# A change to a kernel

A Trainium2 kernel in raw Bass. Each change is traced through the code before it is run; then its result is given, and at the end why.

## The inputs

From the reference program:

~~~python
kernel_name = 'mk_decoder_preln_d2_seqx_r8_04e0b0'
~~~

The reference program's inputs, by name, type and shape:

~~~text
x: float32 [1, 1024, 128]
ctx_768: float32 [1, 6404, 96]
mask_BxS2_bf1: bool [1, 6404]
L0_attn_qkv_w: float32 [384, 128]
L0_attn_q_norm_w: float32 [128]
L0_attn_k_norm_w: float32 [128]
L0_attn_lr_proj_w: float32 [12, 128]
L0_attn_lr_proj_b: float32 [12]
L0_attn_w0: float32 [4, 64, 32]
L0_attn_w1: float32 [4, 32, 64]
L0_attn_w2: float32 [4, 64, 32]
L0_xattn_Wq: float32 [128, 128]
L0_xattn_bq: float32 [128]
L0_xattn_Wk: float32 [96, 128]
L0_xattn_bk: float32 [128]
L0_xattn_Wv: float32 [96, 128]
L0_xattn_bv: float32 [128]
L0_xattn_Wo: float32 [128, 128]
L0_xattn_bo: float32 [128]
L0_ffn_router_w: float32 [160, 128]
L0_ffn_expert_bias: float32 [160]
L0_ffn_w_gate: float32 [160, 64, 128]
L0_ffn_w_down: float32 [160, 128, 64]
L0_ffn_w_gate_shared: float32 [64, 128]
L0_ffn_w_down_shared: float32 [128, 64]
L1_attn_in_proj_w: float32 [128, 512]
L1_attn_conv_w: float32 [256, 4]
L1_attn_conv_b: float32 [256]
L1_attn_x_proj_w: float32 [256, 40]
L1_attn_dt_proj_w: float32 [8, 256]
L1_attn_dt_proj_b: float32 [256]
L1_attn_A_log: float32 [256, 16]
L1_attn_D: float32 [256]
L1_attn_out_proj_w: float32 [256, 128]
L1_attn_ln_g: float32 [128]
L1_attn_ln_b: float32 [128]
L1_xattn_g_norm: float32 [128]
L1_xattn_Wq: float32 [128, 512]
L1_xattn_Wkv: float32 [96, 1024]
L1_xattn_null_kv: float32 [2, 64]
L1_xattn_q_scale: float32 [64]
L1_xattn_k_scale: float32 [64]
L1_xattn_Wo: float32 [512, 128]
L1_xattn_g_out: float32 [128]
L1_ffn_router_gate: float32 [8, 128]
L1_ffn_w_gate: float32 [8, 512, 128]
L1_ffn_router_up: float32 [8, 128]
L1_ffn_w_up: float32 [8, 512, 128]
L1_ffn_router_down: float32 [8, 512]
L1_ffn_w_down: float32 [8, 128, 512]
~~~

## The kernel

This version passes the check below. Parts that the changes do not touch are left out, as marked.

~~~python
import numpy as np
import concourse.bass as bass
from concourse import mybir
from contextlib import ExitStack
P = 128
TOKENS = 1024
TILES = TOKENS // P
D = 128
HALF = TOKENS // 2
F32 = mybir.dt.float32
BF16 = mybir.dt.bfloat16
FP16 = mybir.dt.float16
# ... lines 13 to 19 left out
        self.engine, self.semaphore, self.count, self.turn = engine, semaphore, 0, 0
# ... lines 21 to 71 left out
    hg, cols = u // 2, slice(HALF * (u % 2), HALF * (u % 2) + HALF)
# ... lines 73 to 101 left out
def opening_stage(nc, k, d):
    with ExitStack() as ctx:
        sb = lambda name, shape, dt=F32: ctx.enter_context(nc.sbuf_tensor("a_" + name, shape, dt))
        ps = lambda name, shape: ctx.enter_context(nc.psum_tensor("a_" + name, shape, F32))
        sem = lambda name: k.semaphore("a_" + name)
# ... lines 107 to 122 left out
        k1_full = [sb(f"k1_full{s}", [P, 4, 256]) for s in range(2)]
        k1_high = [sb(f"k1_high{s}", [P, 4, 256], FP16) for s in range(2)]
        qkv_w = sb("qkv_w", [P, 396])
        norm_w = sb("norm_w", [P, 256])
        lr_b = sb("lr_b", [P, 12])
        fast = sb("fast", [P, 3, DHID])
        fast_bd = sb("fast_bd", [P, 3, 256])
        w1t_bd = sb("w1t_bd", [P, 2, 64])
        block_mask = sb("block_mask", [P, P])
        stats, moments = sb("stats", [P, TILES, 6]), sb("moments", [P, TILES, 2])
        var, rstd = sb("var", [P, TILES]), sb("rstd", [P, TILES])
        xn, xnT = sb("xn", [P, TILES, D]), sb("xnT", [P, TOKENS])
        qkv = sb("qkv", [P, TILES, 396])
        sq = sb("sq", [P, TILES, 2, P])
        ms, rms = sb("ms", [P, 16]), sb("rms", [P, 16])
        hs, hn = sb("hs", [P, 64]), sb("hn", [P, 64])
        qk = sb("qk", [P, TILES, 2, P])
        lz, la, le, lu, ll, lrate = [sb(n, [P, TILES, 12]) for n in ("lz", "la", "le", "lu", "ll", "lrate")]
        kl0 = xn
        kl2 = xnT[:].rearrange("p (t f) -> p t f", t=TILES)
        vl1 = sq[:, :, 0, :]
        qT, kT, vT = sb("qT", [P, TOKENS]), sb("kT", [P, TOKENS]), sb("vT", [P, TOKENS])
        sig, sigq, hbm, sg, hid, dhb = [sb(n, [P, 512]) for n in ("sig", "sigq", "hbm", "sg", "hid", "dhb")]
        t1, t2, t3, dgt, dgb = [sb(n, [P, 512]) for n in ("t1", "t2", "t3", "dgt", "dgb")]
        gq, inner = sb("gq", [P, 512]), sb("inner", [P, 512])
        grad, gsq = sb("grad", [P, 3, DHID]), sb("gsq", [P, 3, DHID])
        gsum, gn, gr = sb("gsum", [P, 3]), sb("gn", [P, 3]), sb("gr", [P, 3])
        X, XT = sb("X", [P, 3, DHID]), sb("XT", [DHID, 3, P])
        A, bA, M = sb("A", [P, 3, P]), sb("bA", [P, 3, P]), sb("M", [P, 3, P])
        aI = sb("aI", [P, ROUNDS, P])
        wsq, wn, wr, wnew, ninit = [sb(n, [P, 3, DHID]) for n in ("wsq", "wn", "wr", "wnew", "ninit")]
        half, mhalf, table = sb("half", [P, 3]), sb("mhalf", [P, 16]), sb("table", [P, 1])
        wq0, bq0, bq4, bo0 = sb("wq0", [P, P]), sb("bq0", [P, 1]), sb("bq4", [P, 1]), sb("bo0", [P, P])
        qf, qr = qT, kT
        q_parts = sb("q_parts", [P, 3, TOKENS], BF16)
        psK, psV, psT = ps("K", [P, 2, 512]), ps("V", [P, 512]), ps("T", [P, 4, P])
        B = [ps(f"b{i}", [P, 512]) for i in range(4)]
# ... lines 160 to 171 stand in the diff
        to_sqrt, from_sqrt = sem("to_sqrt"), sem("from_sqrt")
        s_xn, s_xT, s_tr = sem("xn"), sem("xT"), sem("tr")
        s_proj, s_evac = sem("proj"), sem("evac")
        s_abs, s_exp, s_u, s_ln = sem("abs"), sem("exp"), sem("u"), sem("ln")
        s_sq, s_qk, s_tr3, s_T3 = sem("sq"), sem("qk"), sem("tr3"), sem("T3")
        s_fwd, s_qfwd, s_sig, s_sigq = sem("fwd"), sem("qfwd"), sem("sig"), sem("sigq")
        s_inner, s_o, s_od = sem("inner"), sem("o"), sem("od")
        s_grads, s_dX, s_grad2 = sem("grads"), sem("dX"), sem("grad2")
        s_gsum, s_gtot, s_X, s_XT0 = sem("gsum"), sem("gtot"), sem("X"), sem("XT0")
        s_XTs, s_Xs = sem("XTs"), sem("Xs")
        s_A, s_Asb, s_A2, s_M, s_XTp, s_Xp = sem("A"), sem("Asb"), sem("A2"), sem("M"), sem("XTp"), sem("Xp")
        s_wsq, s_wtot, s_wnew, s_wT, s_fast = sem("wsq"), sem("wtot"), sem("wnew"), sem("wT"), sem("fast")
        s_q, s_qf, q_split, q_dram, zeroed = [sem(n) for n in ("q", "qf", "q_split", "q_dram", "zeroed")]
        patched, k1_last = k.patched, k.k1_last
        LOADS_C, LOADS = 8, 11
        CONSTS = 8
        INVERT_AT = {at: slice(1664 * b, 1664 * b + 1664) for b, at in enumerate((0, 6, 19, 32))}
        REST = slice(INVERT_AT[0].stop, KVP)
        KV_CHUNKS = KVT // 2
        TICKS = KVT + 3
        UPDATES = CHUNKS - 1
        def need(e, semaphore, count):
            if count > 0:
                e.wait_ge(semaphore, count)
        with nc.Block() as block:
            @block.sync
            def _(sp):
                sp.dma_start(k.x[:], d.x[0].rearrange("(t p) f -> p t f", p=P)).then_inc(x_loaded, 16)
                for dst, src in ((wk0[:], d.wk0), (wv0[0:CTX, :], d.wv0[0:CTX, :]), (wv0[CTX:, :], d.wv0[CTX:, :]),
                                 (wkv1[0:CTX, :], d.wkv1[0:CTX, :]), (wkv1[CTX:, :], d.wkv1[CTX:, :])):
                    sp.dma_start(dst, src).then_inc(load_c, 16)
                sp.dma_start(real[CTX:CTX + 1, :], d.real_keys.unsqueeze(0)).then_inc(got_real, 16)
                sp.dma_start(real[0:CTX, INVERT_AT[0]], d.real_keys[INVERT_AT[0]].partition_broadcast(CTX))\
                    .then_inc(spread_real, 16)
                for s in range(3):
                    sp.dma_start(ctx_in[s][0:CTX, :], d.ctxT[:, 256 * s:256 * s + 256]).then_inc(got_ctx[s], 16)
                for dst, src in ((ident[:], d.ident), (k.mhalf[:], d.mhalf), (bk0[:], d.bk0)):
                    sp.dma_start(dst, src).then_inc(load_c, 16)
                for dst, src in ((qkv_w[:], d.qkv_w), (fast[:], d.fast), (block_mask[:], d.block_mask),
                                 (lr_b[:], d.lr_b.partition_broadcast(P)), (null_v[:], d.null_v),
                                 (norm_w[:], d.qk_norm_w.partition_broadcast(P)), (fast_bd[:], d.fast_bd),
                                 (w1t_bd[:], d.w1t_bd), (wq0[:], d.x0_wq), (bq0[:], d.x0_bq),
                                 (bo0[:], d.x0_bo.partition_broadcast(P))):
                    sp.dma_start(dst, src).then_inc(load, 16)
                sp.dma_start(real[0:CTX, REST], d.real_keys[REST].partition_broadcast(CTX)).then_inc(spread_rest, 16)
                for row in (80, 112):
                    for head in range(2):
# ... lines 219 to 225 stand in the diff
                near, first_keys = slice(0, 2), slice(0, FIRST_KEYS)
                for n in range(KV_CHUNKS):
                    s = n % 2
                    sp.wait_ge(v1_done, 2 * n + 2)
                    sp.dma_start(d.v1_dram[:, 2 * n:2 * n + 2, :], v1_out[s][:]).then_inc(st_v1[s], 16)
                    sp.wait_ge(first_mm, 2 * n + 2)
                    if n + 3 < KV_CHUNKS:
                        sp.dma_start(ctx_in[n % 3][0:CTX, :], d.ctxT[:, 256 * (n + 3):256 * (n + 3) + 256])\
                            .then_inc(got_ctx[n % 3], 16)
                    sp.wait_ge(v0_done, 2 * n + 2)
                    sp.dma_start(d.v0_dram[:, 2 * n:2 * n + 2, :], v0_out[s][:]).then_inc(st_v0[s], 16)
                    if n == KV_CHUNKS - 1:
                        store_k1(n - 1)
                        sp.wait_ge(q_split, 1)
                        sp.dma_start(d.q0_dram[0:64, :, 0:HALF], q_parts[0:64, :, 0:HALF]).then_inc(q_dram, 16)
                    sp.wait_ge(k0_split, 2 * n + 2)
                    if n == FIRST_KEYS // 256:
                        for st in st_k0:
                            sp.wait_ge(st, 16 * (n // 2))
                    sp.dma_start(d.k0_dram[:, :, 256 * n:256 * n + 256], k0_parts[s][:]).then_inc(st_k0[s], 16)
                    if 0 < n < KV_CHUNKS - 1:
                        store_k1(n - 1)
                    b = n - FIRST_KEYS // 256
                    if 0 <= b < len(K_ROWS):
                        load_key_rows(sp, d, k.ks0, near, first_keys, *K_ROWS[b], k.keys_first)
                    if b == len(K_ROWS):
                        load_key_ones(sp, d, k.ks0, first_keys, k.keys_first)
                sp.wait_ge(q_split, 2)
                sp.dma_start(d.q0_dram[64:P, :, 0:HALF], q_parts[64:P, :, 0:HALF]).then_inc(k.q_rest, 16)
                sp.dma_start(d.q0_dram[:, :, HALF:TOKENS], q_parts[:, :, HALF:TOKENS]).then_inc(k.q_rest, 16)
                sp.wait_ge(q_dram, 16)
                load_queries(sp, k, d, 0, 0, k.q_first)
                for st in (st_v0, st_v1):
                    for s in range(2):
# ... lines 260 to 266 left out
                for s in range(2):
                    sp.wait_ge(st_k0[s], 16 * (KV_CHUNKS // 2))
                    sp.wait_ge(st_k1[s], 32 * (KV_CHUNKS // 2 - s))
            @block.gpsimd
            def _(e):
# ... lines 272 to 278 left out
                def context():
                    for tick in range(TICKS):
# ... lines 281 to 283 left out
                        if 0 <= t < KVT:
                            part = lambda i: k0_parts[t // 2 % 2][:, i, P * (t % 2):P * (t % 2) + P]
                            e.wait_ge(k0_done, t + 1)
                            finish(G.tensor_tensor(kr[:], kf[:], part(0), ALU.subtract), split)
                            finish(G.tensor_tensor(part(1), kr[:], zeros[:, 0:P], ALU.add), split)
                            finish(G.tensor_tensor(kf[:], kr[:], part(1), ALU.subtract), split)
                            finish(G.tensor_tensor(part(2), kf[:], zeros[:, 0:P], ALU.add), k0_split)
                        yield
                        if tick < KVT:
                            e.wait_ge(summed, tick + 1)
                            need(e, kn_done, tick)
                            finish(G.tensor_tensor(kroot[:], ksum[:], mhalf[:, 0:8], ALU.pow), rooted)
# ... lines 296 to 316 left out
                    fill(label)
                for c in range(UPDATES):
                    for label in ("fwd", "hid", "dX", "gtot"):
                        fill(label)
                    power(gr[:], gn[:], half[:])
                    fill("pow")
                    fill("X")
                    for r in range(ROUNDS):
                        for label in ("A", "A2", "Xn"):
                            fill(label)
                    for label in ("wtot", "root", "wT"):
                        fill(label)
                fill("last0")
                fill("last1")
                power(rstd[:], var[:], mhalf[:, 0:8])
                for label in ("q_stats", "q_norm", "q_tr", "q_split"):
                    fill(label)
                fill.rest()
            @block.scalar
            def _(e):
                ACTIVATE = nc.scalar.activation
                def invert(tick):
                    row = real[CTX:CTX + 1, INVERT_AT[tick]]
                    ACTIVATE(row, row, ACT.Copy, scale=-1.0, bias=1.0).then_inc(inverted, 1)
                def context():
                    e.wait_ge(got_real, 16)
                    invert(0)
                    e.wait_ge(load_c, 16 * LOADS_C)
                    e.wait_ge(consts, CONSTS + 2)
                    for tick in range(TICKS):
                        if tick and tick in INVERT_AT:
                            invert(tick)
                        t = tick - 3
                        if 0 <= t < KVT:
# ... lines 351 to 357 stand in the diff
                            s, j = t // 2 % 2, t % 2
                            e.wait_ge(first_mm, t + 1)
                            need(e, k0_split, t)
                            need(e, st_k0[s], 16 * (t // 4))
                            ACTIVATE(kf[:], psV[:, 0:P], ACT.Identity, bias=bk0[:])
                            ACTIVATE(k0_parts[s][:, 0, P * j:P * j + P], psV[:, 0:P], ACT.Identity, bias=bk0[:])\
                                .then_inc(k0_done, 1)
                            need(e, st_v0[s], 16 * (t // 4))
                            ACTIVATE(v0_out[s][:, j, :].rearrange("p (h f) -> p h f", f=32)[:, :, 0:16],
                                     psV[:, P:2 * P].rearrange("p (h f) -> p h f", f=16), ACT.Copy).then_inc(v0_done, 1)
                        yield
                        t = tick
                        if t < KVT:
                            e.wait_ge(k1_mm, t + 1)
                            need(e, summed, t)
                            ACTIVATE(ksq[:], psK[:, t % 2, :], ACT.Square).then_inc(squared, 1)
                        yield
                        if t < KVT:
                            s, j = t // 2 % 2, t % 2
                            e.wait_ge(v1_mm, t + 1)
                            need(e, st_v1[s], 16 * (t // 4))
                            ACTIVATE(v1_out[s][:, j, :], psV[:], ACT.Copy).then_inc(v1_done, 1)
                        yield
                fill = Filler(context())
                fill("stats")
                for j in range(2):
                    e.wait_ge(s_tr, j + 1)
                    ACTIVATE(xnT[:, 512 * j:512 * j + 512], B[j][:], ACT.Copy).then_inc(s_xT, 1)
                fill("xn")
                for t in range(TILES):
                    e.wait_ge(s_proj, t + 1)
                    ACTIVATE(qkv[:, t, :], B[(t + 2) % 4][:, 0:396], ACT.Copy).then_inc(s_evac, 1)
                    if t in (3, 7):
                        fill("proj0" if t == 3 else "proj1")
# ... lines 392 to 414 left out
                def query_gates(c, p):
                    e.wait_ge(s_qfwd, 2 * c + p + 1)
                    need(e, s_inner, 2 * c + p)
                    ACTIVATE(sigq[:, 256 * p:256 * p + 256], B[3][:, 0:256], ACT.Sigmoid).then_inc(s_sigq, 1)
                for c in range(UPDATES):
                    e.wait_ge(s_fwd, 3 * c + 1)
                    need(e, s_grads, 3 * c)
# ... lines 422 to 463 left out
                    e.wait_ge(s_q, j + 1)
                    cols = slice(512 * j, 512 * j + 512)
                    ACTIVATE(qf[:, cols], B[j + 2][:], ACT.Identity, bias=bq4[:], scale=0.25)
                    ACTIVATE(q_parts[:, 0, cols], B[j + 2][:], ACT.Identity, bias=bq4[:], scale=0.25).then_inc(s_qf, 1)
                fill("q_tr")
                fill("q_split")
                fill.rest()
                e.wait_ge(q_dram, 16)
                load_queries(e, k, d, 0, 1, k.q_first)
            @block.tensor
            def _(e):
                T = nc.tensor
                def context():
                    e.wait_ge(load_c, 16 * LOADS_C)
                    e.wait_ge(consts, CONSTS)
                    for tick in range(TICKS):
                        t = tick - 1
                        if 0 <= t < KVT:
                            e.wait_ge(v1_done, t + 1)
                            rows = ctx_in[t // 2 % 3][:, P * (t % 2):P * (t % 2) + P]
                            T.matmul(psV[:, 0:P], wk0[:], rows[0:CTX, :], start=True, stop=True)
                            T.matmul(psV[:, P:2 * P], rows, wv0[:], start=True, stop=True).then_inc(first_mm, 1)
                        yield
                        t = tick
                        if t < KVT:
                            rows = ctx_real[t // 2 % 2][:, P * (t % 2):P * (t % 2) + P]
                            e.wait_ge(masked, t // 2 + 1)
                            need(e, kn_done, t - 1)
                            T.matmul(psK[:, t % 2, :], rows, wkv1[:, 0:512], start=True, stop=True).then_inc(k1_mm, 1)
                        yield
                        if t < KVT:
                            need(e, v0_done, t)
                            T.matmul(psV[:], rows, wkv1[:, 512:1024], start=True, stop=True).then_inc(v1_mm, 1)
                        yield
# ... lines 498 to 504 stand in the diff
                        yield
                fill = Filler(context())
                fill("stats")
                e.wait_ge(s_xn, 1)
                for j in range(2):
                    for t in range(4):
                        ins = T.transpose(B[j][:, P * t:P * t + P], xn[:, 4 * j + t, :], ident[:])
                    ins.then_inc(s_tr, 1)
                fill("xn")
                e.wait_ge(load, 16 * LOADS)
                for t in range(TILES):
                    e.wait_ge(s_xT, 1 if t < 3 else 2)
                    need(e, s_evac, t - 3)
                    T.matmul(B[(t + 2) % 4][:, 0:396], xnT[:, P * t:P * t + P], qkv_w[:],
                             start=True, stop=True).then_inc(s_proj, 1)
                    if t in (3, 7):
                        fill("proj0" if t == 3 else "proj1")
                def weight_totals(n):
                    e.wait_ge(s_wsq, n)
                    T.matmul(B[0][:, 0:192], block_mask[:], wsq[:].rearrange("p a b -> p (a b)"),
                             start=True, stop=True).then_inc(s_wtot, 1)
                e.wait_ge(s_evac, TILES)
                weight_totals(1)
                for label in ("sums", "ms", "qk", "hs"):
                    fill(label)
                e.wait_ge(s_qk, 2)
                e.wait_ge(to_sqrt, 1)
                for j in range(6):
                    need(e, s_T3, j - 3)
                    for t in range(4):
                        src = (qk[:, 4 * (j % 2) + t, 0, :], qk[:, 4 * (j % 2) + t, 1, :],
                               qkv[:, 4 * (j % 2) + t, 256:384])[j // 2]
                        ins = T.transpose(B[j % 4][:, P * t:P * t + P], src, ident[:])
                    ins.then_inc(s_tr3, 1)
# ... lines 539 to 541 left out
                def query_forward(c, p):
                    if p == 0:
                        need(e, s_od, c)
# ... lines 545 to 557 left out
                for c in range(UPDATES):
                    need(e, s_fast, c)
# ... lines 560 to 588 left out
                    for r in range(ROUNDS):
# ... lines 590 to 601 left out
                        need(e, s_Xs, n)
# ... lines 603 to 629 left out
                e.wait_ge(s_inner, 2 * UPDATES + 1)
                outputs(B[2])
                fill("last1")
                fill("q_stats")
                e.wait_ge(s_xn, 2)
                for j in range(2):
                    for t in range(4):
                        ins = T.transpose(B[j][:, P * t:P * t + P], xn[:, 4 * j + t, :], ident[:])
                    ins.then_inc(s_tr, 1)
                fill("q_norm")
                for j in range(2):
                    e.wait_ge(s_xT, j + 3)
                    T.matmul(B[j + 2][:], wq0[:], xnT[:, 512 * j:512 * j + 512], start=True, stop=True).then_inc(s_q, 1)
                fill("q_tr")
                fill("q_split")
                fill.rest()
            @block.vector
            def _(e):
                step = Steps(e, dve)
                V = nc.vector
                def context():
                    def mask_chunk(n):
                        if n == 6:
                            e.wait_ge(spread_rest, 16)
                        if n in (0, 6, 13, 19):
                            e.wait_ge(inverted, (0, 6, 13, 19).index(n) + 1)
                        e.wait_ge(got_ctx[n % 3], 16 * (n // 3 + 1))
                        need(e, v1_mm, 2 * n - 2)
                        V.tensor_tensor(ctx_real[n % 2][:], ctx_in[n % 3][:], real[:, 256 * n:256 * n + 256], ALU.mult)\
                            .then_inc(masked, 1)
                    e.wait_ge(consts, CONSTS)
                    e.wait_ge(spread_real, 16)
                    mask_chunk(0)
                    for tick in range(TICKS):
                        yield
# ... lines 665 to 673 stand in the diff
                            e.wait_ge(rooted, t + 1)
                            need(e, k1_tr, t - 1)
                            V.scalar_tensor_tensor(kn[:, t % 2, :].rearrange("p (h f) -> p h f", h=8),
                                                   kroot[:].unsqueeze(2).to_broadcast([P, 8, 64]), 1e12,
                                                   psK[:, t % 2, :].rearrange("p (h f) -> p h f", h=8),
                                                   ALU.min, ALU.mult).then_inc(kn_done, 1)
                        yield
                        t = tick
                        if t < KVT:
                            e.wait_ge(squared, t + 1)
                            need(e, rooted, t)
                            V.tensor_reduce(ksum[:], ksq[:].rearrange("p (h f) -> p h f", h=8), AX.X, ALU.add)\
                                .then_inc(summed, 1)
                            if t % 2 == 0 and t // 2 + 1 < KV_CHUNKS:
                                mask_chunk(t // 2 + 1)
                        yield
                fill = Filler(context())
                def weight_sums(n):
                    e.wait_ge(s_wtot, n)
                    V.tensor_copy(wn[:, 0, :], B[0][:, 0:64])
                    V.tensor_copy(wn[:, 2, :], B[0][:, 128:192])
                    step(V.tensor_reduce(gn[:, 0:1], wsq[:, 1, :], AX.X, ALU.add))
                    V.tensor_copy(wn[:, 1, :], gn[:, 0:1].to_broadcast([P, DHID])).then_inc(to_sqrt, 1)
                e.wait_ge(x_loaded, 16)
                norm_statistics(nc, step, x, stats, moments, 1e-5, var[:]).then_inc(to_pow, 1)
                fill("stats")
                e.wait_ge(from_pow, 1)
                norm_apply(nc, x, moments, rstd, xn).then_inc(s_xn, 1)
                fill("xn")
                e.wait_ge(load, 16 * LOADS)
                V.tensor_tensor(wsq[:], fast[:], fast[:], ALU.mult).then_inc(s_wsq, 1)
                for r, (a, _, _) in enumerate(NS_COEFFS):
                    V.tensor_scalar(aI[:, r, :], ident[:], a, None, ALU.mult)
                fill("proj0")
                fill("proj1")
# ... lines 709 to 758 left out
                def query_products(c, p):
# ... lines 760 to 762 left out
                    need(e, s_o, c)
# ... lines 764 to 875 left out
    bank = [i % 3 if i < n - 1 or i % 3 else 1 for i in range(n)]
# ... lines 877 to 881 left out
def xattn0_stage(nc, k, d):
    with ExitStack() as ctx:
        sb = lambda name, shape, dt=F32: ctx.enter_context(nc.sbuf_tensor("x_" + name, shape, dt))
        ps = lambda name, shape: ctx.enter_context(nc.psum_tensor("x_" + name, shape, F32))
        sem = lambda name: k.semaphore("x_" + name)
# ... lines 887 to 915 left out
        psE = ps("E", [P, 4, 512])
# ... lines 917 to 973 left out
        with nc.Block() as block:
# ... lines 975 to 1038 left out
            def _(e):
# ... lines 1040 to 1054 left out
                for n in range(3 * EARLY):
# ... lines 1056 to 1058 left out
                    nc.scalar.activation(copied[:, n % 4, :, :], psE[:, 2 * (n % 2):2 * (n % 2) + 2, 0:CHUNK0],
                                         ACT.Copy).then_inc(pre_copied, 1)
                for i in range(COPIED_LEAD):
                    n = 3 * EARLY + i
                    e.wait_ge(pre_mm, 2 * n + 2)
                    nc.scalar.activation(lead_max[:, i, :, :], psE[:, 2 * (n % 2):2 * (n % 2) + 2, 0:CHUNK0],
                                         ACT.Copy).then_inc(pre_copied, 1)
                put_maxima_in_rows(0, EARLY)
                def weights(u, t, g):
# ... lines 1068 to 1073 left out
                    nc.scalar.activation(probs[:, n % 2, 2 * g:2 * g + 2, :], psE[:, 2 * g:2 * g + 2, :],
# ... lines 1075 to 1102 left out
            def _(e):
# ... lines 1104 to 1118 left out
                def scores(u, t, g):
# ... lines 1120 to 1122 left out
                    for low in range(2):
                        for j in range(2):
                            r = slice(64 * j, 64 * j + 64)
                            ins = T.matmul(psE[:, 2 * g + j, :], key_tile(2 * (u // 2) + g, low, t)[r, :], qs[r, u, low, g, :],
# ... lines 1127 to 1185 left out
                for p in range(PAIRS):
# ... lines 1187 to 1190 left out
                    else:
# ... lines 1192 to 1194 left out
                        maximum(0, p, [psE[:, 2 * (n % 2) + j, 0:CHUNK0] for j in range(2)], pre_mm)
                e.wait_ge(load, 16 * LOADS)
                e.wait_ge(q_stack, 32 * (UNITS - 1) * len(QS_ROWS))
                for p in range(COPIED_LEAD):
                    n = 3 * EARLY + p
                    e.wait_ge(pre_copied, n - 1)
                    maximum(1, p, [psE[:, 2 * (n % 2) + j, 0:CHUNK0] for j in range(2)], pre_mm)
# ... lines 1202 to 1381 left out
        sem = lambda name: k.semaphore("f_" + name)
# ... lines 1383 to 1673 left out
def mamba_stage(nc, k, d):
    with ExitStack() as ctx:
        sb = lambda name, shape, dt=F32: ctx.enter_context(nc.sbuf_tensor("ssm_" + name, shape, dt))
        sem = lambda name: k.semaphore("ssm_" + name)
# ... lines 1678 to 1701 left out
        names = ("load load_in load_sel consts dve to_pow from_pow scaled_in bias_mm biased xn tr xT xz copied conv_done "
                 "silu_done dbc_mm dbc_done c_stored dt_mm z_done neg exped one lned inved soft driver a_exp "
                 "a_done b_mm decayed driven scanned was_read y_mm y_all gated out_mm added").split()
        S = {n: sem(n) for n in names}
# ... lines 1706 to 1941 left out
    V = nc.vector
# ... lines 1943 to 1952 left out
def xattn1_stage(nc, k, d):
    with ExitStack() as ctx:
        sb = lambda name, shape, dt=F32: ctx.enter_context(nc.sbuf_tensor("y_" + name, shape, dt))
        ps = lambda name, shape: ctx.enter_context(nc.psum_tensor("y_" + name, shape, F32))
        sem = lambda name: k.semaphore("y_" + name)
# ... lines 1958 to 1960 left out
        q_full, q_high = sb("q_full", [P, 4, TOKENS]), sb("q_high", [P, 4, TOKENS], FP16)
# ... lines 1962 to 1967 left out
        qscale, kscale, g_norm = sb("qscale", [P, 1]), sb("kscale", [P, 1]), sb("g_norm", [P, 1])
# ... lines 1969 to 1986 left out
        psE = ps("E", [P, 4, 512])
# ... lines 1988 to 1990 left out
        names = ("load consts dve to_pow from_pow xn tr xT wq_done q_mm squared summed rooted q_done q_tr q_full_done "
                 "q_high_done q_done_rest inverted_q scored exped pv max_mm max_done spare_mm spare_copied merged "
                 "summed_v m_ready m_tr m_row m_placed "
                 "o_mm o_copied s_mm inverted on_done y_mm y_done").split()
        S = {n: sem(n) for n in names}
# ... lines 1996 to 2026 left out
        def early_place(q):
            return psO_pair[:] if q == 3 else psE[:, 2 * q - 2:2 * q, :]
        def lead_place(c, q):
            slot = (SPARES * c + q - 1) % 2
            return psE[:, 2 * slot:2 * slot + 2, :]
        def head_rows(j):
            return slice(DH1 * j, DH1 * j + DH1)
        with nc.Block() as block:
            @block.sync
            def _(sp):
                column = lambda v: v.rearrange("(f o) -> f o", o=1)
                for dst, src in ((g_norm[:], column(d.x1_g)), (wq[:], d.x1_wq), (wo[:], d.x1_wo),
                                 (qscale[0:DH1, :], column(d.x1_qs)), (qscale[DH1:P, :], column(d.x1_qs)),
# ... lines 2040 to 2043 left out
                def load_keys(pair, at, n):
                    slot = pair % 2
                    for dst, src in ((keys_high, d.k1_high), (keys, d.k1_dram)):
# ... lines 2047 to 2096 left out
            def _(e):
                A = nc.scalar.activation
                A(qroot[:, 0:1], ident[:, 0:1], ACT.Sqrt).then_inc(S["rooted"], 1)
                for j in range(2):
                    e.wait_ge(S["tr"], j + 1)
                    A(xnT[:, 512 * j:512 * j + 512], psE[:, j, :], ACT.Copy).then_inc(S["xT"], 1)
                for t in range(TILES):
                    e.wait_ge(S["q_mm"], t + 1)
                    A(q_sb[:, t, :], psE[:, (t + 2) % 4, :], ACT.Copy)
                    if t >= 2:
                        e.wait_ge(S["summed"], t - 1)
                    A(qsq[:, t % 2, :], psE[:, (t + 2) % 4, :], ACT.Square).then_inc(S["squared"], 1)
                e.wait_ge(S["summed"], TILES)
                e.wait_ge(S["rooted"], 1)
                A(qroot[:], qsum[:], ACT.Sqrt).then_inc(S["rooted"], 1)
                for g in range(4):
                    e.wait_ge(S["q_tr"], g + 1)
                    A(q_full[:, g, :], psE[:, 2 * (g % 2):2 * (g % 2) + 2, :].rearrange("p a b -> p (a b)"),
                      ACT.Copy, scale=qscale[:, 0:1]).then_inc(S["q_full_done"], 1)
# ... lines 2116 to 2144 left out
                for u in range(UNITS):
                    def body(c):
                        for i in range(TILES_IN_TURN):
                            if not left_out(c, i):
# ... lines 2149 to 2152 left out
                                A(probs[:, i, :], psE[:, 2 * (i % 2):2 * (i % 2) + 2, :].rearrange("p a b -> p (a b)"),
                                  ACT.Exp, bias=mask_bias[:, c * TILES_IN_TURN + i:c * TILES_IN_TURN + i + 1])\
                                    .then_inc(S["exped"], ends(c, i))
                            if c == 0 and i == 1 and u:
                                copy_output(u - 1)
                            if i == 0 and not (u == 0 and c == 0):
                                copy_spare(*before(u, c), 3)
                            if i >= 2:
                                copy_spare(*ahead(u, c), i - 1)
                            if c == KEY_TURNS - 1 and i == 1 and u + 1 < UNITS:
                                put_maxima_in_rows(u + 1)
                    def copy_output(u):
                        e.wait_ge(S["o_mm"], u + 1)
                        if u:
                            e.wait_ge(S["y_mm"], u)
                        A(o_sb, psO[u % 2], ACT.Copy).then_inc(S["o_copied"], 1)
                    for c in range(KEY_TURNS):
                        body(c)
                copy_output(UNITS - 1)
            @block.tensor
            def _(e):
                T = nc.tensor
                for j in range(2):
                    e.wait_ge(S["xn"], j + 1)
                    for t in range(4):
                        ins = T.transpose(psE[:, j, P * t:P * t + P], xn[:, 4 * j + t, :], ident[:])
                    ins.then_inc(S["tr"], 1)
                e.wait_ge(S["load"], 16 * LOADS)
                e.wait_ge(S["wq_done"], 1)
                for t in range(TILES):
                    e.wait_ge(S["xT"], 1 if t in (0, 2, 3) else 2)
                    if t >= 4:
                        e.wait_ge(S["squared"], t - 3)
                    T.matmul(psE[:, (t + 2) % 4, :], xnT[:, P * t:P * t + P], wq[:], start=True, stop=True)\
                        .then_inc(S["q_mm"], 1)
                for g in range(4):
                    if g:
                        e.wait_ge(S["q_done_rest"], g)
                    else:
                        e.wait_ge(S["q_done"], 1)
                    if g >= 2:
                        e.wait_ge(S["q_high_done"], g - 1)
                    for t in range(TILES):
                        ins = T.transpose(psE[:, 2 * (g % 2) + t // 4, P * (t % 4):P * (t % 4) + P],
                                          q_sb[:, t, P * g:P * g + P], ident[:])
                    ins.then_inc(S["q_tr"], 1)
                e.wait_ge(S["q_high_done"], 4)
                def maximum(u, c, q, out, done):
                    q0 = HALF * (u % 2) + P * q
                    for j in range(2):
                        r = head_rows(j)
                        ins = T.matmul(out[:, j, 0:width(c)], q_high[r, u // 2, q0:q0 + P],
                                       keys_high[r, u // 2 % 2, c * 512:c * 512 + width(c)], start=True, stop=True)
                    ins.then_inc(done, 1)
                def earliest(u, c):
                    e.wait_ge(S["max_done"], number(u, c) + MAX0)
                    maximum(u, c, 0, psM, S["max_mm"])
                def early_spare(c, q):
                    e.wait_ge(S["spare_copied"], spare_number(0, c, q) + (SPARE0 - SPARES + 1))
                    maximum(0, c, q, early_place(q), S["spare_mm"])
                def lead_spare(c, q):
                    e.wait_ge(S["spare_copied"], spare_number(1, c, q) + (SPARE0 - 1))
                    maximum(1, c, q, lead_place(c, q), S["spare_mm"])
                def next_maximum(u, c, q):
                    if u >= UNITS:
                        return
                    if q != 1:
                        e.wait_ge(S["spare_copied"], spare_number(u, c, max(q, 1)) + SPARE0)
                    if q < 2:
                        e.wait_ge(S["max_done"], number(u, c) + (q + MAX0))
                    maximum(u, c, q, psM, S["spare_mm"] if q else S["max_mm"])
                def scores(u, tile, slot, n):
                    if tile >= REAL_TILES:
                        return
                    if n >= 2:
                        e.wait_ge(S["exped"], n - 1)
                    q0 = HALF * (u % 2)
                    for j in range(2):
                        r = head_rows(j)
                        T.matmul(psE[:, 2 * slot + j, :], keys[r, u // 2 % 2, tile * P:tile * P + P],
                                 q_full[r, u // 2, q0:q0 + HALF], start=True, stop=False)
                    for j in range(2):
                        r = head_rows(j)
                        ins = T.matmul(psE[:, 2 * slot + j, :], m_ones[r, :], m_rows[r, u % 2, :], start=False, stop=True)
# ... lines 2237 to 2322 left out
            def _(e):
# ... lines 2324 to 2327 left out
                norm_statistics(nc, step, x, stats, moments, 1e-5, var[:]).then_inc(S["to_pow"], 1)
                step(V.tensor_reduce(top[:], x[:], AX.X, ALU.max))
                mean, variance = moments[:, :, 0], moments[:, :, 1]
                step(V.tensor_tensor(top[:], top[:], mean, ALU.subtract))
                e.wait_ge(S["from_pow"], 1)
                step(V.tensor_tensor(top[:], top[:], rstd[:], ALU.mult))
                step(V.reciprocal(top[:], top[:]))
                step(V.tensor_tensor(scale[:], top[:], rstd[:], ALU.mult))
                step(V.tensor_tensor(top[:], scale[:], scale[:], ALU.mult))
                step(V.tensor_tensor(top[:], top[:], variance, ALU.mult))
                V.tensor_scalar(var[:], top[:], 1e-5, None, ALU.add).then_inc(S["to_pow"], 1)
                e.wait_ge(S["load"], 16 * LOADS)
                V.tensor_scalar(wq[:], wq[:], g_norm[:, 0:1], None, ALU.mult).then_inc(S["wq_done"], 1)
                step(V.tensor_copy(mask_bias[:], mask_u8[:]))
                step(V.tensor_scalar(mask_bias[:], mask_bias[:], -MASKED, MASKED, ALU.mult, ALU.add))
                step(V.scalar_tensor_tensor(qscale[:], qscale[:], SCALE1, kscale[:], ALU.mult, ALU.mult))
                e.wait_ge(S["from_pow"], 2)
                step(V.tensor_tensor(scale[:], scale[:], rstd[:], ALU.mult))
                for j in range(2):
                    for t in range(4 * j, 4 * j + 4):
                        ins = V.tensor_scalar(xn[:, t, :], x[:, t, :], moments[:, t, 0:1], scale[:, t:t + 1],
                                              ALU.subtract, ALU.mult)
                    ins.then_inc(S["xn"], 1)
                for t in range(TILES):
                    e.wait_ge(S["squared"], t + 1)
                    V.tensor_reduce(qsum[:, 8 * t:8 * t + 8], qsq[:, t % 2, :].rearrange("p (a f) -> p a f", f=DH1),
                                    AX.X, ALU.add).then_inc(S["summed"], 1)
                e.wait_ge(S["rooted"], 2)
                step(V.tensor_scalar(qroot[:], qroot[:], 1e-12, None, ALU.max))
                V.reciprocal(qsum[:], qroot[:]).then_inc(S["inverted_q"], 1)
                e.wait_ge(S["inverted_q"], 1)
                def unit_length(g):
                    heads = q_sb[:, :, P * g:P * g + P].rearrange("p t (h f) -> p t h f", f=DH1)
                    by_head = qsum[:].rearrange("p (t h) -> p t h", t=TILES)[:, :, 2 * g:2 * g + 2]
                    V.tensor_tensor(heads, heads, by_head.unsqueeze(3).to_broadcast([P, TILES, 2, DH1]), ALU.mult)\
                        .then_inc(S["q_done"], 1)
                def lower_part(g):
                    e.wait_ge(S["q_full_done"], g + 1)
                    V.tensor_scalar(q_high[:, g, :], psE[:, 2 * (g % 2):2 * (g % 2) + 2, :].rearrange("p a b -> p (a b)"),
                                    qscale[:, 0:1], None, ALU.mult).then_inc(S["q_high_done"], 1)
                unit_length(0)
                for g in range(4):
                    lower_part(g)
                def take(u, c):
                    if u < UNITS:
                        e.wait_ge(S["max_mm"], number(u, c) + 1)
                        if u >= 2:
                            e.wait_ge(S["m_ready"], u - 1)
                        V.tensor_reduce(maxima[:, u % 2, :, 0, c:c + 1], psM[:, :, 0:width(c)], AX.X, ALU.max)\
                            .then_inc(S["max_done"], 1)
                def merge(u, c):
                    if u >= UNITS or c == 0:
                        return
                    e.wait_ge(S["spare_copied"], spare_number(u, c, 3) + 1 + SPARE0)
                    e.wait_ge(S["merged"], merge_number(u, c) + MERGED0)
                    so_far = running[:, u % 2, :, :, 0:width(c)]
                    new = copied[:, merge_number(u, c) % 2, :, :, 0:width(c)]
                    V.tensor_tensor(so_far, so_far, new, ALU.max).then_inc(S["merged"], 1)
                def give_maxima(u, part):
                    r = running[:, u % 2, :, :, :].rearrange("p g j n -> p (g j) n")
                    mine = maxima[:, u % 2, :, :, :]
                    if part == 0:
                        e.wait_ge(S["merged"], merge_number(u, KEY_TURNS) + MERGED0)
                        step(V.tensor_tensor(r[:, :, 0:256], r[:, :, 0:256], r[:, :, 256:512], ALU.max))
                    elif part == 1:
                        step(V.tensor_tensor(r[:, :, 0:128], r[:, :, 0:128], r[:, :, 128:256], ALU.max))
                    elif part == 2:
                        spare = mine[:, :, 1:4, 0].rearrange("p j q -> p q j")
                        step(V.tensor_reduce(spare, running[:, u % 2, :, :, 0:128], AX.X, ALU.max))
                    else:
                        e.wait_ge(S["max_done"], number(u, KEY_TURNS) + MAX0)
                        step(V.tensor_reduce(mneg[:], mine.rearrange("p j q n -> p (j q) n"), AX.X, ALU.max, negate=True))
                        step(V.tensor_copy(mpart[:, 0, :], mneg[:]))
                        step(V.tensor_tensor(mres[:], mneg[:], mpart[:, 0, :], ALU.subtract))
                        step(V.tensor_copy(mpart[:, 1, :], mres[:]))
                        if u:
                            e.wait_ge(S["m_tr"], u)
# ... lines 2405 to 2501 left out
def moe1_stage(nc, k, d):
    with ExitStack() as ctx:
        sb = lambda name, shape, dt=F32: ctx.enter_context(nc.sbuf_tensor("g_" + name, shape, dt))
        sem = lambda name: k.semaphore("g_" + name)
# ... lines 2506 to 2527 left out
        names = ("load w_in_loaded w_down_loaded dve to_pow from_pow xn tr xT_all logits_mm logits_sb diffed exped in_mm "
                 "mixed silu_done inter_done i_tr iT rd_mm down_mm ddiff dexp y_done").split()
        S = {n: sem(n) for n in names}
        LOADS = 3
        ITEMS = 2 * E1
        def need(e, semaphore, count):
            if count > 0:
                e.wait_ge(semaphore, count)
# ... lines 2536 to 2548 left out
        with nc.Block() as block:
# ... lines 2550 to 2560 left out
            def _(e):
# ... lines 2562 to 2569 left out
                for t in range(TILES):
                    e.wait_ge(S["mixed"], ITEMS * t + ITEMS - 1)
                    need(e, S["inter_done"], t)
                    A(silu[:], gate[1][:], ACT.Silu).then_inc(S["silu_done"], 1)
                    e.wait_ge(S["i_tr"], t + 1)
                    need(e, S["down_mm"], 2 * t)
                    need(e, S["rd_mm"], t)
# ... lines 2577 to 2580 left out
            def _(e):
# ... lines 2582 to 2594 left out
                def products(t, items):
                    if t == TILES:
                        return
                    for n in items:
                        if (t, n) == (0, 2):
                            e.wait_ge(S["logits_sb"], 1)
                        need(e, S["mixed"], ITEMS * t + n - 3)
                        T.matmul(B[n % 4][:], xnT[:, P * t:P * t + P], w_in[:, n // 2, n % 2, :], start=True, stop=True)\
                            .then_inc(S["in_mm"], 1)
                def turn(t):
                    e.wait_ge(S["inter_done"], t + 1)
                    need(e, S["iT"], t)
# ... lines 2607 to 2615 left out
                def down(t, g):
                    e.wait_ge(S["iT"], t + 1)
                    need(e, S["y_done"], 2 * t + g - 1)
# ... lines 2619 to 2634 left out
            def _(e):
# ... lines 2636 to 2653 left out
                def mix(t, items):
                    if t == TILES:
                        return
                    for n in items:
# ... lines 2658 to 2661 left out
                        need(e, S["mixed"], ITEMS * t + n - 1)
# ... lines 2663 to 2667 left out
                def multiply(t):
                    e.wait_ge(S["silu_done"], t + 1)
                    e.wait_ge(S["mixed"], ITEMS * t + ITEMS)
                    need(e, S["i_tr"], t)
# ... lines 2672 to 2713 left out
class Kernel:
# ... lines 2715 to 2722 left out
    def semaphore(self, name):
# ... lines 2724 to 2735 left out
def decoder(nc, d):
    with ExitStack() as stack:
        k = Kernel(nc, stack)
        with nc.sbuf_tensor("f_xnT", [P, TOKENS], F32) as k.f_xnT:
            with nc.sbuf_tensor("qs", [P, 4, 2, 2, HALF], BF16) as k.qs,\
                    nc.sbuf_tensor("ks0", [P, 2, 2, FIRST_KEYS], BF16) as k.ks0, nc.semaphore("q_first") as k.q_first,\
                    nc.semaphore("keys_first") as k.keys_first, nc.semaphore("q_rest") as k.q_rest,\
                    nc.semaphore("k1_last") as k.k1_last, nc.semaphore("patched") as k.patched:
# ... lines 2744 to 2821 left out
def kernel(**inputs):
# ... lines 2823 to 2829 left out
    for name, shape, dt in (("k0_dram", (P, 3, KVP), BF16), ("v0_dram", (P, KVT, 256), F32),
                            ("v1_dram", (P, KVT, 512), F32), ("k1_dram", (P, 4, KVP), F32), ("k1_high", (P, 4, KVP), FP16),
# ... lines 2832 to 2838 left out
~~~

## The check

Each version is built for the chip and then run in the instruction-level simulator with its race detector on. The run must end, and the outputs must be finite and agree with the reference within bounds. A version can fail by a data race, a semaphore race, a deadlock, NaN or inf, wrong values, a read of memory that it has not written, or a refusal by the build. The simulator fills memory that was never written with NaN and refuses most reads of bytes that still belong to an earlier tile.

## Change 1, to the kernel above

~~~diff
--- before.py
+++ after.py
@@ -160,12 +160,12 @@
         load_c, consts = sem("load_c"), sem("consts")
         got_ctx = [sem(f"got_ctx{s}") for s in range(3)]
         k1_mm, v1_mm, first_mm, k1_tr = [sem(n) for n in ("k1_mm", "v1_mm", "first_mm", "k1_tr")]
-        squared, v1_done, v0_done, k0_done, q_full_done = [
-            sem(n) for n in ("squared", "v1_done", "v0_done", "k0_done", "q_full_done")]
+        squared, v1_done, v0_done, k0_done, full_done = [
+            sem(n) for n in ("squared", "v1_done", "v0_done", "k0_done", "full_done")]
         got_real, spread_real, spread_rest = sem("got_real"), sem("spread_real"), sem("spread_rest")
         inverted, masked = sem("inverted"), sem("masked")
-        summed, rooted, kn_done, q_high_done, k0_split, split = [
-            sem(n) for n in ("summed", "rooted", "kn_done", "q_high_done", "k0_split", "split")]
+        summed, rooted, kn_done, high_done, k0_split, split = [
+            sem(n) for n in ("summed", "rooted", "kn_done", "high_done", "k0_split", "split")]
         st_k0, st_v0, st_v1, st_k1 = [[sem(f"{n}{s}") for s in range(2)] for n in ("st_k0_", "st_v0_", "st_v1_", "st_k1_")]
         x_loaded, load, dve = sem("x_loaded"), sem("load"), sem("dve")
         to_pow, from_pow = sem("to_pow"), sem("from_pow")
@@ -219,7 +219,8 @@
                         low, r = row_place(row, head)
                         sp.dma_start(k.qs[r:r + 16, :, low, :, :], d.x0_zeros).then_inc(zeroed, 16)
                 def store_k1(n):
-                    sp.wait_ge(q_high_done, 2 * n + 2)
+                    sp.wait_ge(full_done, 2 * n + 2)
+                    sp.wait_ge(high_done, 2 * n + 2)
                     for dst, src in ((d.k1_dram, k1_full), (d.k1_high, k1_high)):
                         sp.dma_start(dst[:, :, 256 * n:256 * n + 256], src[n % 2][:])\
                             .then_inc(st_k1[n % 2] if n < KV_CHUNKS - 1 else k1_last, 16)
@@ -351,7 +352,7 @@
                             e.wait_ge(k1_tr, t + 1)
                             need(e, st_k1[t // 2 % 2], 32 * (t // 4))
                             ACTIVATE(k1_full[t // 2 % 2][:, :, P * (t % 2):P * (t % 2) + P], psT[:], ACT.Copy)\
-                                .then_inc(q_full_done, 1)
+                                .then_inc(full_done, 1)
                         yield
                         t = tick - 1
                         if 0 <= t < KVT:
@@ -498,7 +499,8 @@
                         t = tick - 2
                         if 0 <= t < KVT:
                             e.wait_ge(kn_done, t + 1)
-                            need(e, q_high_done, t)
+                            need(e, full_done, t)
+                            need(e, high_done, t)
                             for h in range(4):
                                 ins = T.transpose(psT[:, h, :], kn[:, t % 2, P * h:P * h + P], ident[:])
                             ins.then_inc(k1_tr, 1)
@@ -665,9 +667,10 @@
                         t = tick - 3
                         if 0 <= t < KVT:
                             s, cols = t // 2 % 2, slice(P * (t % 2), P * (t % 2) + P)
-                            e.wait_ge(q_full_done, t + 1)
+                            e.wait_ge(k1_tr, t + 1)
+                            need(e, st_k1[s], 32 * (t // 4))
                             V.tensor_copy(k1_high[s][:, :, cols], psT[:])\
-                                .then_inc(q_high_done, 1)
+                                .then_inc(high_done, 1)
                         yield
                         t = tick - 1
                         if 0 <= t < KVT:
~~~

### Trace

1. The diff, hunk by hunk.
- Hunk 1: renames `q_full_done` to `full_done` and `q_high_done` to `high_done` in `opening_stage`, both the variable and the semaphore name.
- Hunk 2: `store_k1(n)` on the sync queue gains `sp.wait_ge(full_done, 2 * n + 2)` beside the wait on `high_done`. It touches `k1_full`, `k1_high`, `st_k1`, `k1_last`.
- Hunk 3: the ScalarE copy `psT[:]` to `k1_full` increments `full_done`; rename only.
- Hunk 4: the TensorE transposes into `psT` wait `need(e, full_done, t)` and `need(e, high_done, t)`.
- Hunk 5: the VectorE copy `psT[:]` to `k1_high` loses `e.wait_ge(q_full_done, t + 1)`, and gains `e.wait_ge(k1_tr, t + 1)` and `need(e, st_k1[s], 32 * (t // 4))`.

2. Names. Do the new names clash with anything, or leave an old name in use? `sem` in this stage prefixes `"a_"`, giving `a_full_done` and `a_high_done`; no printed line declares either elsewhere. The names `q_full_done` and `q_high_done` in `xattn1_stage` go through `S[...]` with prefix `"y_"` and are separate semaphores. The body of `Kernel.semaphore` is left out. The four printed uses of the old variables are all renamed.

3. Shape of `psT`. It is declared `ps("T", [P, 4, P])` in F32: 4 × 128 × 4 B = 2048 B per partition. The other PSUM tensors are `psK` 4096 B, `psV` 2048 B and four `B` of 2048 B. The sum is 4096 + 2048 + 2048 + 8192 = 16384 B, the whole 16 KiB of a partition. Eight banks are filled exactly, so `psT` is one whole bank over all 128 partitions, which is all four quadrants. No allocation changes.

4. TensorE writes to `psT` against the readers of the previous tile. At tick t + 2 TensorE runs `e.wait_ge(kn_done, t + 1)`, `need(e, full_done, t)`, `need(e, high_done, t)`, four transposes, and `ins.then_inc(k1_tr, 1)` on the last.
- t = 0: both `need` calls have count 0 and emit nothing; no earlier reader exists in this loop.
- t = 1: waits `full_done >= 1` and `high_done >= 1`, the two copies of tile 0.
- t = KVT − 1: waits for KVT − 1 on both, the copies of tile KVT − 2.
Each semaphore has one incrementing engine, attached to the copy itself. The write-after-read on `psT` is closed by those two `need` lines. The added one is required now, since `high_done` no longer implies `full_done`.

5. Readers against the writer. Does the single increment cover all four transposes? The Trainium skill, "TensorE: Matmul & The Clock Gate", says matmuls start and end in program order, which makes one increment on the last sound. ScalarE has `e.wait_ge(k1_tr, t + 1)`, and VectorE now has the same line. TensorE cannot issue tile t + 1 until both copies of t finish (step 4), so `k1_tr` stands at exactly t + 1 during both reads. Both readers see finished data of tile t.

6. Reuse of `k1_high[s]` against the stores. `store_k1(n)` issues two DMAs, each adding 16 to `st_k1[n % 2]`, so 32 per chunk.
- t = 0..3 (chunks 0, 1): `32 * (t // 4)` = 0, first use of each slot.
- t = 4, 5 (chunk 2, s = 0): waits `st_k1[0] >= 32`, both DMAs of chunk 0.
- t = 6, 7 (chunk 3, s = 1): `st_k1[1] >= 32`, chunk 1.
- t = 8 (chunk 4): `st_k1[0] >= 64`, chunks 0 and 2.
Can a later store fill the count early? The store of chunk 2 waits `high_done >= 6`, which follows VectorE's own wait at t = 4 and 5, so only chunk 0's DMAs can supply the first 32. For the last chunk, KV_CHUNKS − 1, the wait needs the store of chunk KV_CHUNKS − 3, which increments `st_k1` and not `k1_last`. The new `need` line closes this reuse, with the same counts ScalarE uses.

7. Stores against the copies. `store_k1(0)` waits for 2 on both semaphores: tiles 0 and 1 in `k1_full[0]` and `k1_high[0]`. `store_k1(n)` waits for 2n + 2, tiles up to 2n + 1. Both DMA sources are complete at issue; the added wait on `full_done` supplies what the old chain gave indirectly.

8. A cycle of waits? VectorE's new wait at t = 4 needs `store_k1(0)`, issued in sync trip n = 1 after `k0_split >= 4`. Before the change VectorE waited `q_full_done >= 5`, and ScalarE reached that only after the identical `need(e, st_k1[0], 32)` and `k1_tr >= 5`. So each new VectorE wait was already implied by the wait it replaces. The added `full_done` waits on TensorE and sync were implied by `high_done` at the same count. The new waits are a subset of the old ordering, and no cycle can form from them.

9. The two readers against each other. The removed `e.wait_ge(q_full_done, t + 1)` placed VectorE's read of `psT` after ScalarE's. Does another line still order them?
- ScalarE, tick 3, t = 0: `e.wait_ge(k1_tr, 1)`, no `st_k1` wait, then `ACTIVATE(k1_full[0][:, :, 0:128], psT[:], ACT.Copy)`.
- VectorE, tick 3, t = 0: `e.wait_ge(k1_tr, 1)`, no `st_k1` wait, then `V.tensor_copy(k1_high[0][:, :, 0:128], psT[:])`.
Indirect order: before its copy VectorE has passed `e.wait_ge(squared, 3)` at tick 2, which covers ScalarE's Square of tick 2, an instruction earlier than the tick 3 copy. ScalarE before its copy has passed `need(e, summed, 2)`, VectorE's reduce of tick 1, also earlier. VectorE holds no wait on `full_done` any more, and ScalarE has none on `high_done`. The same holds at t = 4, where both wait `k1_tr >= 5` and `st_k1[0] >= 32`, and at the last tile. The positions of the `fill` calls in the main bodies are partly left out; the context lines themselves give no order for any of the KVT tiles.
Is read against read harmful? The Trainium skill, "PSUM — Partial Sum Buffer", states that two engines on one bank and quadrant at once raise `PSUM_COLLISION`, ScalarE read with VectorE read included, and that colliding readers mostly receive wrong data. Both instructions read the whole bank on all quadrants (step 3), released by one increment. This is an unordered bank conflict.

10. Operands. No operand changed: an F32 read from PSUM into FP16 in SBUF on VectorE, one PSUM input, which is legal. The instruction count per engine is unchanged apart from waits.

11. Weighing. Steps 4 to 8 close the write-after-read on `psT`, the slot reuse, the stores and the deadlock question. Step 9 leaves ScalarE and VectorE reading the bank of `psT` with no semaphore between them, from tile 0 at tick 3 onward. Wrong values in `k1_full` or `k1_high` would only follow from that conflict. The forecast is a PSUM bank conflict reported as a data race, with some room for a pass if an unprinted wait happens to separate the pair or two reads go unreported.

Verdict before the run: it fails with a data race (chance of passing: 14 in 100).

### Result

The version failed with a data race.

~~~text
PsumBankConflict: PSUM bank conflict (core 0): Activation READ(a_T) and the earlier DVE READ(a_T) both use PSUM bank 3, partitions 0-31, and nothing orders them: the earlier instruction is DVE instruction #40 and engine Activation is only synchronized with DVE instructions through #36.
Prior Instruction I-3388 : DVE TensorCopy wait:S[a_k1_tr]>=1 out=[dt.float16@a_k1_high0_set:[[1024, 128], [256, 4], [1, 128]]] in=[dt.float32@a_T_set:[[512, 128], [1, 512]]]  update:S[a_high_done]++1
Current Instruction I-1198 : ACT Activation wait:S[a_k1_tr]>=1 out=[dt.float32@a_k1_full0_set:[[1024, 128], [256, 4], [1, 128]]] in=[dt.float32@a_T_set:[[512, 128], [1, 512]], 0, 1, 0] func=ActivationFunctionType.Copy  update:S[a_full_done]++1
~~~

## Why change 1 failed

Another version passed the same check. Against the failing version:

~~~diff
--- before.py
+++ after.py
@@ -500,7 +500,6 @@
                         if 0 <= t < KVT:
                             e.wait_ge(kn_done, t + 1)
                             need(e, full_done, t)
-                            need(e, high_done, t)
                             for h in range(4):
                                 ins = T.transpose(psT[:, h, :], kn[:, t % 2, P * h:P * h + P], ident[:])
                             ins.then_inc(k1_tr, 1)
@@ -667,9 +666,8 @@
                         t = tick - 3
                         if 0 <= t < KVT:
                             s, cols = t // 2 % 2, slice(P * (t % 2), P * (t % 2) + P)
-                            e.wait_ge(k1_tr, t + 1)
-                            need(e, st_k1[s], 32 * (t // 4))
-                            V.tensor_copy(k1_high[s][:, :, cols], psT[:])\
+                            e.wait_ge(full_done, t + 1)
+                            V.tensor_copy(k1_high[s][:, :, cols], k1_full[s][:, :, cols])\
                                 .then_inc(high_done, 1)
                         yield
                         t = tick - 1
@@ -2194,7 +2192,7 @@
                     else:
                         e.wait_ge(S["q_done"], 1)
                     if g >= 2:
-                        e.wait_ge(S["q_high_done"], g - 1)
+                        e.wait_ge(S["q_full_done"], g - 1)
                     for t in range(TILES):
                         ins = T.transpose(psE[:, 2 * (g % 2) + t // 4, P * (t % 4):P * (t % 4) + P],
                                           q_sb[:, t, P * g:P * g + P], ident[:])
@@ -2366,8 +2364,7 @@
                         .then_inc(S["q_done"], 1)
                 def lower_part(g):
                     e.wait_ge(S["q_full_done"], g + 1)
-                    V.tensor_scalar(q_high[:, g, :], psE[:, 2 * (g % 2):2 * (g % 2) + 2, :].rearrange("p a b -> p (a b)"),
-                                    qscale[:, 0:1], None, ALU.mult).then_inc(S["q_high_done"], 1)
+                    V.tensor_copy(q_high[:, g, :], q_full[:, g, :]).then_inc(S["q_high_done"], 1)
                 unit_length(0)
                 for g in range(4):
                     lower_part(g)
~~~

`psT` (`a_T`) is 4 × 128 × 4 B = 2048 B per partition, one whole bank (bank 3, after `psK` and `psV`). The change replaced VectorE's `e.wait_ge(q_full_done, t + 1)` with `e.wait_ge(k1_tr, t + 1)`. In the passing kernel the removed wait put `V.tensor_copy(k1_high[s][:, :, cols], psT[:])` after ScalarE's copy of `psT[:]` into `k1_full`. Now, at t = 0, I-3388 and I-1198 both wait only for `a_k1_tr >= 1`. ScalarE is synchronized with VectorE through #36, and the copy is #40.

The deciding rule is in the Trainium skill, "PSUM — Partial Sum Buffer": two engines may not use one bank and quadrant at once, two reads included. The message applies the same rule.

In the repair VectorE waits on `e.wait_ge(full_done, t + 1)` and copies from `k1_full[s][:, :, cols]` in SBUF. ScalarE is then the only reader of `psT`, so TensorE's `need(e, high_done, t)` can go. `k1_high` reuse is covered through `full_done`, which follows ScalarE's `st_k1` wait. This cures the fault.

A chip would be harmed too. By that page, overlapping reads raise `PSUM_COLLISION` (status 1004) and mostly return wrong data. Overlap is likely, since one increment releases both; not run on a chip.

The trace in hindsight. Step 9 decided it: it named both copies at t = 0, released by `k1_tr >= 1`, the pair in the message. Step 3's layout agrees with bank 3.

Step 2 is false in "The four printed uses of the old variables are all renamed": there are five, three of `q_high_done` and two of `q_full_done`; four are renamed and VectorE's wait is deleted.

Step 2 rested on the left-out `Kernel.semaphore`, step 9 on left-out `fill` positions. The result settles both doubts of step 11: no unprinted wait orders the pair, and two reads are reported. The run stopped at tile 0.

To carry over. When a change lets ScalarE and VectorE read one PSUM tile off the producer's semaphore instead of one after the other, check that a wait still orders the two readers, since two reads of one bank and quadrant collide. Letting the second engine copy from the first engine's SBUF result removes the shared bank.
